# A change to a kernel

A Trainium2 kernel in Tile for eight cores. Each change is traced through the code before it is run; then its result is given, and at the end why.

## The inputs

From the reference program:

~~~python
kernel_name = 'mk_cond_resid_d4_seqx_r8_10d49c'
~~~

The reference program's inputs, by name, type and shape, before any split over the cores:

~~~text
x: bfloat16 [128, 32, 128]
cond_8: bfloat16 [128, 8]
L0_cond_skill_gate: bfloat16 [8, 128, 512]
L0_cond_skill_up: bfloat16 [8, 128, 512]
L0_cond_skill_down: bfloat16 [8, 512, 128]
L0_cond_shared_gate: bfloat16 [128, 512]
L0_cond_shared_up: bfloat16 [128, 512]
L0_cond_shared_down: bfloat16 [512, 128]
L1_cond_W_base: bfloat16 [128, 128]
L1_cond_b_base: bfloat16 [128]
L1_cond_As: bfloat16 [8, 16, 128]
L1_cond_Bs: bfloat16 [8, 128, 16]
L2_cond_weight: bfloat16 [8, 128, 128]
L2_cond_mask: bfloat16 [128, 128]
L2_cond_bias: bfloat16 [128]
L3_cond_W_up: bfloat16 [8, 256, 128]
L3_cond_b_up: bfloat16 [8, 256]
L3_cond_W_gate: bfloat16 [8, 256, 128]
L3_cond_b_gate: bfloat16 [8, 256]
L3_cond_W_down: bfloat16 [8, 128, 256]
L3_cond_b_down: bfloat16 [8, 128]
~~~

## The kernel

This version passes the check below.

~~~python
import concourse.bass as bass
from concourse.libnrt import CoreAddress, get_dma_mask_from_physical, logical_to_physical_core_id
from concourse import mybir
from concourse.dve_ops import TENSOR_MUL_SAT
BF = mybir.dt.bfloat16
F32 = mybir.dt.float32
AF = mybir.ActivationFunctionType
OP = mybir.AluOpType
AX = mybir.AxisListType
ET = mybir.EngineType
E, B = 8, 16
WD_ON_DVE = [2, 3, 13]
Z_ENGINE = "vvpvapvaapvvpavvpavpapvvpvvvpvvv"
ON_ACT = {'x2': [1, 1, 1, 1, 1], 'x3': [1, 1, 1, 1, 1], 'od': [1, 1, 1, 1, 1], 'mine': [1, 1, 1, 1, 1]}
BANKS = {'A': ['pg', 'pg', 'pg', 'pg', 'pg'], 'B': ['sel', 'sel', 'sel', 'sel', 'sel'], 'C': ['pu', 'pu', 'pu', 'pu', 'pu'], 'D': ['pg', 'pg', 'pg', 'pg', 'pg'], 'F': ['sel', 'sel', 'sel', 'sel', 'sel']}
GROUPS = [(0, 4), (4, 4), (8, 3), (11, 3), (14, 2)]
A8 = ("core_a", "core_b", "hbm")
def input_shard_spec():
    return {"x": (A8, None, None), "cond_8": (A8, None), "L3_cond_W_up": (A8, None, None),
            "L3_cond_W_gate": (A8, None, None), "L3_cond_W_down": (A8, None, None)}
def kernel(tc, ins, outs):
    nc = tc.nc
    with tc.sbuf_pool(name="sb", bufs=1) as sb, tc.sbuf_pool(name="wk", bufs=3) as wk, \
            tc.psum_pool(name="ps", bufs=1) as ps:
        body(tc, nc, ins, outs, sb, wk, ps)
def body(tc, nc, ins, outs, sb, wk, ps):
    pe, act, dve, pool, sp = nc.tensor, nc.scalar, nc.vector, nc.gpsimd, nc.sync
    def T(name, shape, dt=BF):
        return sb.tile(shape, dt, name=name)
    def P(name, shape, tag, dt=F32):
        return ps.tile(shape, dt, name=name, tag=tag, bufs={"pg": 3, "pu": 3, "sel": 2}[tag])
    def mm(out, lhsT, rhs, start=True, stop=True, **k):
        pe.matmul(out=out, lhsT=lhsT, rhs=rhs, start=start, stop=stop, **k)
    outer = tc.manual_schedule(engines={ET.PE, ET.SP})
    outer.__enter__()
    region = tc.manual_schedule(engines={ET.DVE, ET.Activation, ET.Pool})
    region.__enter__()
    cond = T("cond", [B, E])
    sp.dma_start(out=cond[:], in_=ins["cond_8"][:, :])
    x = T("x", [128, 4, 128])
    sp.dma_start(out=x[:], in_=ins["x"][:, :, :].rearrange("b (q j) d -> (b q) j d", j=4))
    act.preload_act_table(AF.Gelu_apprx_tanh)
    wb, as_, bs = T("wb", [128, 128]), T("as", [128, 128]), T("bs", [128, E, 16])
    gw, uw, dw = [], [], []
    for n in range(E + 1):
        gw.append(T(f"gw{n}", [128, 512]))
        uw.append(T(f"uw{n}", [128, 512]))
        dw.append(T(f"dw{n}", [128, 4, 128]))
    loads = {}
    def load_expert(n):
        g, u, d = [ins[f"L0_cond_shared_{k}"][:, :] if n == 0 else ins[f"L0_cond_skill_{k}"][n - 1] for k in ("gate", "up", "down")]
        loads["g", n] = sp.dma_start(out=gw[n][:], in_=g)
        loads["u", n] = sp.dma_start(out=uw[n][:], in_=u)
        sp.dma_start(out=dw[n][:], in_=d.rearrange("(p c) d -> p c d", c=4))
    w3u, w3g, w3d = T("w3u", [128, 2, 128]), T("w3g", [128, 2, 128]), T("w3d", [128, 256])
    w2, mk = T("w2", [128, 8, 128]), T("mk", [128, 128])
    sp.dma_start(out=w3u[:], in_=ins["L3_cond_W_up"][0].rearrange("(c h) d -> h c d", c=2))
    sp.dma_start(out=w3g[:], in_=ins["L3_cond_W_gate"][0].rearrange("(c h) d -> h c d", c=2))
    sp.dma_start(out=w3d[:], in_=ins["L3_cond_W_down"][0])
    sp.dma_start(out=bs[:], in_=ins["L1_cond_Bs"][:, :, :].rearrange("e o r -> o e r"))
    sp.dma_start(out=mk[:], in_=ins["L2_cond_mask"][:, :])
    bb, b2, bia = T("bb", [128, 1]), T("b2", [128, 1]), T("bia", [128, 640])
    dve.memset(bia[:], 0.0)
    load_expert(0)
    load_expert(1)
    for e in range(2, 4):
        load_expert(e)
    sp.dma_start(out=w2[:], in_=ins["L2_cond_weight"][:, :, :].rearrange("g (l o) t -> (g l) o t", l=16))
    for e in range(4, E + 1):
        load_expert(e)
    sp.dma_start(out=bb[:], in_=ins["L1_cond_b_base"][:].unsqueeze(1))
    sp.dma_start(out=b2[:], in_=ins["L2_cond_bias"][:].unsqueeze(1))
    sp.dma_start(out=bia[0:E, 0:256], in_=ins["L3_cond_b_up"][:, :])
    sp.dma_start(out=bia[0:E, 256:512], in_=ins["L3_cond_b_gate"][:, :])
    sp.dma_start(out=bia[0:E, 512:640], in_=ins["L3_cond_b_down"][:, :])
    wall, walld = T("wall", [128, 8, 512]), T("walld", [128, 8, 256])
    every = [T(f"every{g}", [16 * n, 8, 256]) for g, (_, n) in enumerate(GROUPS)]
    cctx = tc.collective(replica_groups=[list(range(8))], shared_outs=[wall[:], walld[:]] + [t[:] for t in every], sems=len(GROUPS) + 2)
    cc = cctx.__enter__()
    warm, ones = T("warm", [128, 128]), T("ones", [128, 512])
    od = [T(f"od{g}", [128, 96 + 16 * n]) for g, (_, n) in enumerate(GROUPS)]
    dve.memset(warm[:], 0.0)
    pwarm = P("pwarm", [128, 512], "sel")
    def keep_warm(n, out=pwarm):
        for _ in range(n):
            mm(out[:], warm[:], warm[:].unsqueeze(1).broadcast_to([128, 4, 128]))
    keep_warm(6)
    ident, identf = T("ident", [128, 128]), T("identf", [B, B], F32)
    pool.memset(ident[:], 0.0)
    pool.affine_select(out=ident[:], in_=ident[:], compare_op=OP.not_equal, fill=1.0, base=0, pattern=[[-1, 128]], channel_multiplier=1)
    tri = T("tri", [B, B])
    pool.memset(tri[:], 32.0)
    pool.affine_select(out=tri[:], in_=tri[:], compare_op=OP.is_ge, fill=0.0, base=0, pattern=[[1, B]], channel_multiplier=-1)
    iot = T("iot", [B, E], F32)
    pool.iota(iot[:], pattern=[[1, E]], base=0, channel_multiplier=0, allow_small_or_imprecise_dtypes=True)
    base = T("base", [1, E])
    pool.iota(base[:], pattern=[[512, E]], base=-32, channel_multiplier=0, allow_small_or_imprecise_dtypes=True)
    one, c32 = T("one", [1, B]), T("c32", [B, 1])
    pool.memset(one[:], 1.0)
    pool.memset(c32[:], 32.0)
    idw = T("idw", [B, 2, B], F32)
    for k in range(2):
        pool.tensor_scalar(out=idw[:, k], in0=ident[0:B, 0:B], scalar1=512.0 / (k + 1), scalar2=None, op0=OP.mult)
    pool.tensor_copy(out=identf[:], in_=ident[0:B, 0:B])
    xs = T("xs", [128, E, 512])
    pool.memset(xs[:, :, 0:32], 0.0)
    crep = T("crep", [B, E, 16])
    pool.tensor_copy(out=crep[:], in_=cond[:].unsqueeze(2).broadcast_to([B, E, 16]))
    pool.dma_start(out=wb[:], in_=ins["L1_cond_W_base"][:, :])
    pool.dma_start(out=as_[:], in_=ins["L1_cond_As"][:, :, :].rearrange("e r c -> (e r) c"))
    dl, ohtok = T("dl", [128, 16], F32), T("ohtok", [128, B, 32])
    dve.memset(ohtok[:], 0.0)
    dve.memset(ones[:], 1.0)
    for g, (_, n) in enumerate(GROUPS):
        dve.memset(od[g][:, 32 * n:], 0.0)
    dve.tensor_reduce(out=dl[:], in_=ident[:].rearrange("p (e l) -> p l e", e=E), axis=AX.X, op=OP.add)
    mx, mi = T("mx", [B, E]), T("mi", [B, E], mybir.dt.uint32)
    dve.max(out=mx[:], in_=cond[:])
    dve.max_index(out=mi[:], in_max=mx[:], in_values=cond[:])
    df, th, w12 = T("df", [B, 1], F32), T("th", [B, 1], F32), T("w12", [B, 2], F32)
    mif = T("mif", [B, 2], F32)
    dve.tensor_copy(out=mif[:], in_=mi[:, 0:2])
    dve.tensor_tensor(out=df[:], in0=mx[:, 0:1], in1=mx[:, 1:2], op=OP.subtract)
    oh = T("oh", [B, 2, E])
    dve.tensor_tensor(out=oh[:], in0=iot[:].unsqueeze(1).broadcast_to([B, 2, E]), in1=mif[:].unsqueeze(2).broadcast_to([B, 2, E]), op=OP.is_equal)
    act.activation(out=th[:], in_=df[:], func=AF.Tanh, scale=0.5)
    i16 = ident[0:B, 0:B]
    pcum = P("pcum", [B, E], "sel")
    mm(pcum[:], one[:], base[:], stop=False)
    mm(pcum[:], tri[:], oh[:, 0], start=False, stop=False)
    mm(pcum[:], tri[:], oh[:, 1], start=False)
    xt = T("xt", [128, 512])
    pxt = P("pxt", [128, 4, 128], "pg", BF)
    for j in range(4):
        pe.transpose(out=pxt[:, j], in_=x[:, j, :], identity=ident[:])
    pyc = P("pyc", [128, B], "pu")
    mm(pyc[:], crep[:].rearrange("b e l -> b (e l)"), i16)
    yc, yb, yc2 = T("yc", [128, B], F32), T("yb", [128, 16, B]), T("yc2", [128, B], F32)
    act.copy(out=xt[:].rearrange("p (q j) -> p j q", j=4), in_=pxt[:])
    act.copy(out=yc[:], in_=pyc[:])
    posf, junk = T("posf", [B, 2], F32), T("junk", [B, 2, E], F32)
    for k in range(2):
        dve.scalar_tensor_tensor(out=junk[:, k], in0=pcum[:], scalar=1.0, in1=oh[:, k], op0=OP.mult, op1=OP.mult, accum_out=posf[:, k:k + 1])
    prow = P("prow", [1, 72], "sel")
    mm(prow[:, 40:72], mif[:, 0:1], idw[:].rearrange("p k b -> p (k b)"))
    mm(prow[:, 32:40], c32[:], oh[:, 0], stop=False)
    mm(prow[:, 32:40], c32[:], oh[:, 1], start=False)
    for k in range(2):
        mm(prow[:, B * k:B * k + B], posf[:, k:k + 1], identf[:])
    dve.tensor_scalar(out=w12[:, 0:1], in0=th[:], scalar1=0.5, scalar2=0.5, op0=OP.mult, op1=OP.add)
    dve.tensor_scalar(out=w12[:, 1:2], in0=th[:], scalar1=-0.5, scalar2=0.5, op0=OP.mult, op1=OP.add)
    whl = T("whl", [B, 2, 2])
    dve.tensor_copy(out=whl[:, 0], in_=w12[:])
    dve.tensor_tensor(out=whl[:, 1], in0=w12[:], in1=whl[:, 0], op=OP.subtract)
    idx = T("idx", [1, 72], mybir.dt.int32)
    dve.tensor_copy(out=idx[:, 0:32], in_=prow[:, 0:32])
    dve.tensor_scalar(out=idx[:, 32:40], in0=prow[:, 32:40], scalar1=32.0, scalar2=None, op0=OP.max)
    dve.tensor_copy(out=idx[:, 40:72], in_=prow[:, 40:72])
    pw = P("pw", [128, 3, B], "sel")
    for k in range(2):
        for q in range(2):
            mm(pw[:, k], whl[:, q, k:k + 1].broadcast_to([B, 128]), i16, start=q == 0, stop=q == 1)
    mm(pw[0:E, 2], oh[:, 0], i16)
    p3 = P("p3", [128, 8, 128], "pu", BF)
    for c in range(2):
        pe.transpose(out=p3[:, c], in_=w3u[:, c], identity=ident[:])
        pe.transpose(out=p3[:, 2 + c], in_=w3g[:, c], identity=ident[:])
        pe.transpose(out=p3[:, 4 + c], in_=w3d[:, 128 * c:128 * c + 128], identity=ident[:])
    pe.transpose(out=p3[:, 6], in_=bs[:].rearrange("p e r -> p (e r)"), identity=ident[:])
    pe.transpose(out=p3[:, 7], in_=mk[:], identity=ident[:])
    mine3, mine3d, bsT, mkt = T("mine3", [128, 512]), T("mine3d", [128, 256]), T("bsT", [128, 128]), T("mkt", [128, 16, 8])
    act.copy(out=mine3[:], in_=p3[:, 0:4])
    act.copy(out=bsT[:], in_=p3[:, 6])
    def regs(engine, lo, hi, top):
        return nc.values_load_multi_w_load_instructions(idx[0:1, lo:hi], engines=[engine], min_val=0, max_val=top,
                                                        skip_runtime_bounds_check_because="slots and counts are computed above and bounded by 8 regions of 512 columns")[1]
    posv, posa, posp = regs(ET.DVE, 0, 32, 4064), regs(ET.Activation, 0, 32, 4064), regs(ET.Pool, 0, 32, 4064)
    region.__exit__(None, None, None)
    xsf = xs[:].rearrange("p e n -> p (e n)")
    moves = []
    for j in range(32):
        k, b = divmod(j, B)
        src = xt[:, 32 * b:32 * b + 32]
        n = (0, 2, 0, 1, 2, 0, 1, 2, 0, 0, 2)[j % 11]
        m = (dve.tensor_copy, act.copy, pool.tensor_copy)[n](out=xsf[:, bass.ds((posv, posa, posp)[n][j], 32)], in_=src)
        for o in moves:
            tc.declare_no_dep(m.ins, o.ins, reason="no two slots overlap")
        moves.append(m)
    region = tc.manual_schedule(engines={ET.DVE, ET.Activation, ET.Pool})
    region.__enter__()
    pool.tensor_tensor(out=wb[:], in0=wb[:], in1=ident[:], op=OP.add)
    pool.tensor_scalar(out=yc2[:], in0=yc[:], scalar1=2.0, scalar2=None, op0=OP.mult)
    pool.tensor_tensor(out=yb[:], in0=yc[:].unsqueeze(1).broadcast_to([128, 16, B]), in1=dl[:].unsqueeze(2).broadcast_to([128, 16, B]), op=OP.mult)
    bbf = T("bbf", [128, 2], F32)
    shp = {}
    def shapes(nm, et, eng):
        n = regs(et, 32, 40, 512)
        shp[nm] = [eng.shape_register(e) for e in range(E)]
        for h in range(2):
            eng.move_shape(shp[nm][4 * h:4 * h + 4], [[(1, v)] for v in n[4 * h:4 * h + 4]])
    shapes("pe", ET.PE, pe)
    dve.tensor_copy(out=mine3d[:], in_=p3[:, 4:6])
    dve.tensor_copy(out=mkt[:].rearrange("p l o -> p (l o)"), in_=p3[:, 7])
    shapes("dve", ET.DVE, dve)
    bsy = T("bsy", [128, B, 128])
    for q in range(4):
        pool.tensor_tensor(out=bsy[:, 4 * q:4 * q + 4], in0=bsT[:].unsqueeze(1).broadcast_to([128, 4, 128]),
                           in1=yc2[:, 4 * q:4 * q + 4].unsqueeze(2).broadcast_to([128, 4, 128]), op=OP.mult)
    cc.remote_dma_broadcast_einops(wall[:], mine3[:], remote_sem=cc.sems[-1], repeat="R p f -> S p R f")
    tc.add_manual_dep(cc.last_trigger.ins, loads["u", 3].ins.name, mybir.DependencyInfo(mybir.DependencyClass.Sync, mybir.DependencyReason.DATA), reason="weights that are used earlier come first")
    wk12, xb = T("wk12", [128, 2, B], F32), T("xb", [128, 512])
    m2t, lt = T("m2t", [128, B, 16, 8]), T("lt", [128, B, 128])
    pieces = {}
    def l_piece(q):
        p = pieces["l", q] = P("pl", [128, 4, 128], "sel")
        mm(p[:], wb[:], ident[:].unsqueeze(1).broadcast_to([128, 4, 128]), stop=False)
        mm(p[:], as_[:], bsy[:, 4 * q:4 * q + 4], start=False)
    def l_out(q):
        act.copy(out=lt[:, 4 * q:4 * q + 4], in_=pieces["l", q][:])
    def m2_piece(q):
        p = pieces["m", q] = P("psel", [128, 2, 16, B], "sel")
        for k in range(2):
            mm(p[:, k], w2[:, 2 * q + k, :], yb[:])
    def m2_out(q):
        dve.tensor_tensor(out=m2t[:, :, :, 2 * q:2 * q + 2].rearrange("p b l o -> p o l b"), in0=pieces["m", q][:],
                          in1=mkt[:, :, 2 * q:2 * q + 2].rearrange("p l o -> p o l").unsqueeze(3).broadcast_to([128, 2, 16, B]), op=OP.mult)
    wsu, wsd = [T(f"wsu{b}", [128, 512]) for b in range(B)], [T(f"wsd{b}", [128, 256]) for b in range(B)]
    ei = {}
    def ws_begin():
        cc.wait_inc(cc.sems[-1], 16, acquire=[wall[:]])
        ei[0], ei[1] = regs(ET.Pool, 40, 56, 3584), regs(ET.DVE, 40, 56, 3584)
    def wsd_begin():
        cc.wait_inc(cc.sems[-2], 16, acquire=[walld[:]])
        ei[2] = regs(ET.Pool, 56, 72, 1792)
    def ws(b):
        on_dve = b % 4 == 3
        (dve if on_dve else pool).tensor_copy(out=wsu[b][:], in_=wall[:].rearrange("p r f -> p (r f)")[:, bass.ds(ei[on_dve][b], 512)])
    def wsd_copy(b):
        on_dve = False
        (dve if on_dve else pool).tensor_copy(out=wsd[b][:], in_=walld[:].rearrange("p r f -> p (r f)")[:, bass.ds(ei[2 + on_dve][b], 256)])
    def send_d():
        cc.remote_dma_broadcast_einops(walld[:], mine3d[:], remote_sem=cc.sems[-2], repeat="R p f -> S p R f")
        tc.add_manual_dep(cc.last_trigger.ins, loads["g", E - 1].ins.name, mybir.DependencyInfo(mybir.DependencyClass.Sync, mybir.DependencyReason.DATA), reason="the experts' weights come first")
    ohs = T("ohs", [E, B])
    def small_out():
        act.copy(out=wk12[:], in_=pw[:, 0:2])
        act.copy(out=ohs[:], in_=pw[0:E, 2])
        pool.tensor_copy(out=ohtok[0:E], in_=ohs[:].unsqueeze(2).broadcast_to([E, B, 32]))
    def small_late():
        pool.tensor_copy(out=bbf[:, 0:1], in_=bb[:])
        pool.tensor_copy(out=bbf[:, 1:2], in_=b2[:])
    ys = T("ys", [128, E * 512])
    hx, py, pgs, pus, ges = {}, {}, {}, {}, {}
    def down(i):
        n, c = divmod(i, 4)
        if c == 0:
            py[n] = P("py", [128, 512], "sel")
            if n == 0:
                mm(py[0][:], ident[:], xt[:], stop=False)
        if n == 0:
            mm(py[0][:], dw[0][:, c, :], hx.pop(i)[:], start=False, stop=c == 3)
            return
        r = shp["pe"][n - 1]
        mm(py[n][:].shape_from_register(r), dw[n][:, c, :], hx.pop(i)[:].shape_from_register(r), start=c == 0, stop=c == 3)
    def y_out(n):
        if n == 0:
            act.copy(out=xb[:], in_=py[0][:])
            return
        d, a, y = shp["dve"][n - 1], shp["act"][n - 1], ys[:, 512 * (n - 1):512 * n]
        if n == E:
            dve.custom_op(TENSOR_MUL_SAT, out=y.shape_from_register(d), in0=ones[:].shape_from_register(d), in1=py[n][:].shape_from_register(d), s0=3.3e38, s1=-3.3e38)
        else:
            act.activation(out=y.shape_from_register(a), in_=py[n][:].shape_from_register(a), func=AF.Copy)
    def first(w, p, i):
        n, c = divmod(i, 4)
        if n == 0:
            return mm(p[:], w[0][:, c::4], xt[:])
        r = shp["pe"][n - 1]
        g = pe.matmul(out=p[:].shape_from_register(r), lhsT=w[n][:, c::4], rhs=xs[:, n - 1].shape_from_register(r), start=True, stop=True)
        if i == 4 and w is gw:
            for m in moves:
                tc.add_manual_dep(g.ins, m.ins.name, mybir.DependencyInfo(mybir.DependencyClass.Sync, mybir.DependencyReason.DATA), reason="all slots are filled")
    def gate(i):
        pgs[i] = P("pg", [128, 512], "pg")
        first(gw, pgs[i], i)
    def up(i):
        pus[i] = P("pu", [128, 512], "pu")
        first(uw, pus[i], i)
    def gelu(i):
        ges[i] = wk.tile([128, 512], BF, name="gx", bufs=10)
        if i < 4:
            act.activation(out=ges[i][:], in_=pgs.pop(i)[:], func=AF.Gelu_apprx_tanh)
        else:
            a = shp["act"][i // 4 - 1]
            act.activation(out=ges[i][:].shape_from_register(a), in_=pgs.pop(i)[:].shape_from_register(a), func=AF.Gelu_apprx_tanh)
        if i == 3:
            shapes("act", ET.Activation, act)
    def prod(i):
        hx[i] = wk.tile([128, 512], BF, name="hx", bufs=16)
        if i < 4:
            dve.tensor_tensor(out=hx[i][:], in0=ges.pop(i)[:], in1=pus.pop(i)[:], op=OP.mult)
        else:
            d = shp["dve"][i // 4 - 1]
            dve.custom_op(TENSOR_MUL_SAT, out=hx[i][:].shape_from_register(d), in0=ges.pop(i)[:].shape_from_register(d),
                          in1=pus.pop(i)[:].shape_from_register(d), s0=3.3e38, s1=-3.3e38)
    def ws_dve(q):
        if q == 0:
            ws_begin()
            for b in range(B):
                if b % 4 != 3:
                    ws(b)
            send_d()
            small_late()
        ws(4 * q + 3)
    kinds = {"g": gate, "u": up, "G": gelu, "H": prod, "d": down, "Y": y_out, "l": l_piece, "L": l_out, "m": m2_piece, "M": m2_out,
             "w": ws_dve, "s": lambda q: small_out()}
    script = ("g0 g1 g2 u0 G0 u1 G1 u2 H0 G2 g3 H1 g4 s0 u3 G3 g5 d0 H2 G4 G5 g6 u4 g7 H3 d1 G6 G7 g8 u5 d2 G8 H4 g9 H5 u6 g10 G9 d3 H6 G10 u7 g11 u8 l0 H7 Y0 H8 G11 "
              "g12 u9 L0 g13 u10 H9 m0 H10 g14 u11 G12 u12 M0 G13 l1 G14 H11 g15 g16 L1 H12 u13 g17 d4 H13 d5 u14 d6 u15 H14 G15 d7 u16 G16 m1 H15 G17 g18 H16 Y1 g19 "
              "u17 G18 u18 M1 l2 G19 H17 u19 L2 H18 m2 H19 M2 m3 g20 g21 g22 M3 u20 G20 u21 u22 G21 l3 G22 H20 g23 H21 g24 L3 g25 d8 H22 u23 d9 d10 u24 w0 d11 G23 "
              "u25 w1 G24 d12 d13 H23 G25 d14 g26 H24 d15 Y2 g27 G26 g28 H25 u26 G27 d16 u27 H26 G28 d17 g29 u28 H27 Y3 g30 d18 G29 g31 H28 u29 G30 d19 d20 H29 G31 "
              "u30 d21 g32 H30 Y4 g33 u31 g34 G32 d22 H31 d23 G33 u32 u33 G34 d24 H32 g35 d25 Y5 u34 H33 d26 G35 d27 H34 u35 d28 Y6 d29 H35 d30 d31 d32 w2 Y7 d33 d34 "
              "d35 w3 Y8")
    for w in script.split():
        kinds[w[0]](int(w[1:]))
    wsd_begin()
    act.preload_act_table(AF.Silu)
    n_g = len(GROUPS)
    ei[3] = regs(ET.DVE, 56, 72, 1792)
    z, x2, x3 = T("z", [128, B, 2, 32]), T("x2", [128, B, 32]), T("x3", [128, B, 32])
    s3, h3 = ([T(f"{m}{g}", [128, 2, 32 * n]) for g, (_, n) in enumerate(GROUPS)] for m in ("s3_", "h3_"))
    mine = [T(f"mine{g}", [16 * n, 256]) for g, (_, n) in enumerate(GROUPS)]
    def junk(n):
        keep_warm(n, P("junk_ps", [128, 512], "sel"))
    def scaled(i):
        b, k = divmod(i, 2)
        out, w, at = z[:, b, k], wk12[:, k, b:b + 1], B * k + b
        if Z_ENGINE[i] == "v":
            dve.tensor_scalar(out=out, in0=ys[:, bass.ds(posv[at], 32)], scalar1=w, scalar2=None, op0=OP.mult)
        elif Z_ENGINE[i] == "a":
            act.activation(out=out, in_=ys[:, bass.ds(posa[at], 32)], func=AF.Copy, scale=w)
        else:
            pool.tensor_tensor(out=out, in0=ys[:, bass.ds(posp[at], 32)], in1=w.broadcast_to([128, 32]), op=OP.mult)
    def wd(b):
        v = b in WD_ON_DVE
        (dve if v else pool).tensor_copy(out=wsd[b][:], in_=walld[:].rearrange("p r f -> p (r f)")[:, bass.ds(ei[2 + v][b], 256)])
    def add_bias(kind, g, out, in_, col):
        if ON_ACT[kind][g]:
            act.activation(out=out, in_=in_, func=AF.Identity, bias=bbf[:, col:col + 1])
        else:
            dve.tensor_scalar(out=out, in0=in_, scalar1=bbf[:, col:col + 1], scalar2=None, op0=OP.add)
    def copy(kind, g):
        return act.copy if ON_ACT[kind][g] else dve.tensor_copy
    class Tail:
        def __init__(self, g):
            self.g, (self.b0, self.n) = g, GROUPS[g]
            self.bs_ = range(self.b0, self.b0 + self.n)
            self.s = slice(self.b0, self.b0 + self.n)
            self.oh = ohtok[:, self.s].rearrange("p b n -> p (b n)")
        def bank(self, name, shape, w):
            return P(f"{name}_{self.g}", shape, BANKS[w][self.g])
        def bx(self):
            self.p2 = self.bank("p2", [128, self.n, 32], "A")
            for j, b in enumerate(self.bs_):
                mm(self.p2[:, j], lt[:, b], xb[:, 32 * b:32 * b + 32], start=j == 0, stop=False, skip_group_check=True)
        def bs(self):
            for j, b in enumerate(self.bs_):
                for k in range(2):
                    mm(self.p2[:, j], lt[:, b], z[:, b, k], start=False, stop=j == self.n - 1 and k == 1, skip_group_check=True)
        def x2(self):
            add_bias("x2", self.g, x2[:, self.s], self.p2[:], 0)
        def x3m(self):
            self.p3 = self.bank("p3", [128, self.n, 32], "B")
            mm(self.p3[:], ident[:], x2[:, self.s], stop=False, skip_group_check=True)
            for j, b in enumerate(self.bs_):
                mm(self.p3[:, j], m2t[:, b].rearrange("p l o -> p (l o)"), x2[:, b], start=False, stop=j == self.n - 1, skip_group_check=True)
        def x3(self):
            add_bias("x3", self.g, x3[:, self.s], self.p3[:], 1)
        def bias(self):
            self.pgu = self.bank("pgu", [128, 4, 128], "C")[:, :, 0:32 * self.n]
            for c in range(4):
                mm(self.pgu[:, c], bia[:, 128 * c:128 * c + 128], self.oh, start=c == 0, stop=False, skip_group_check=True)
        def up(self):
            for c in range(4):
                for j, b in enumerate(self.bs_):
                    mm(self.pgu[:, c, 32 * j:32 * j + 32], wsu[b][:, 128 * c:128 * c + 128], x3[:, b], start=False, stop=c == 3 and j == self.n - 1, skip_group_check=True)
        def silu(self):
            act.activation(out=s3[self.g][:], in_=self.pgu[:, 0:2], func=AF.Silu)
        def h(self):
            dve.tensor_tensor(out=h3[self.g][:], in0=s3[self.g][:], in1=self.pgu[:, 2:4], op=OP.mult)
        def down(self):
            self.pd = self.bank("pd", [128, self.n, 32], "D")
            mm(self.pd[:], ident[:], x3[:, self.s], start=True, stop=False, skip_group_check=True)
            mm(self.pd[:], bia[:, 512:640], self.oh, start=False, stop=False, skip_group_check=True)
            for j, b in enumerate(self.bs_):
                for c in range(2):
                    mm(self.pd[:, j], wsd[b][:, 128 * c:128 * c + 128], h3[self.g][:, c, 32 * j:32 * j + 32], start=False, stop=j == self.n - 1 and c == 1, skip_group_check=True)
        def od(self):
            copy("od", self.g)(out=od[self.g][:, 0:32 * self.n].rearrange("p (t m) -> p t m", t=2), in_=self.pd[:].rearrange("p b (n t) -> p t (b n)", t=2))
        def pf(self):
            m = 16 * self.n
            self.pf_ = self.bank("pf", [96, 256], "F")
            for t in range(2):
                mm(self.pf_[:, 128 * t:128 * t + 128], od[self.g][:, m * t:m * t + 96], ident[:])
        def mine(self):
            copy("mine", self.g)(out=mine[self.g][:], in_=self.pf_[0:16 * self.n])
    tails = [Tail(g) for g in range(n_g)]
    script = ("bx:1 wd:15 bx:2 bx:0 bias:1 wd:8 z:0 z:10 bias:2 z:1 z:2 z:4 bias:0 z:3 z:5 z:7 z:6 z:9 junk:2 z:14 z:8 z:15 z:12 bs:0 z:13 z:11 z:19 z:18 z:20 z:21 "
              "z:25 bs:1 x2:0 z:26 z:16 z:29 z:17 z:28 z:30 x3m:0 z:31 x2:1 z:24 z:23 bs:2 wd:7 wd:3 x3:0 wd:2 bx:4 x3m:1 wd:13 wd:0 x2:2 bs:4 z:22 up:0 z:27 x3:1 "
              "wd:1 x2:4 x3m:2 wd:5 up:1 silu:0 wd:6 x3:2 bx:3 bs:3 h:0 silu:1 wd:10 x3m:4 up:2 x2:3 wd:4 h:1 down:0 x3:4 wd:14 silu:2 x3m:3 down:1 od:0 wd:9 h:2 "
              "x3:3 bias:3 wd:12 od:1 pf:0 up:3 wd:11 mine:0 down:2 silu:3 pf:1 bias:4 od:2 up:4 h:3 mine:1 pf:2 silu:4 down:3 mine:2 h:4 od:3 down:4 pf:3 od:4 "
              "mine:3 pf:4 mine:4")
    for w in script.split():
        f, g = w.split(":")
        if f in ("z", "wd", "junk"):
            {"z": scaled, "wd": wd, "junk": junk}[f](int(g))
        else:
            getattr(tails[int(g)], f)()
    region.__exit__(None, None, None)
    outer.__exit__(None, None, None)
    o = outs[0][:, :, :].rearrange("(r b) (n t) d -> b n r (t d)", r=8, t=2)
    for arm in tc.SwitchCoreId([ET.Pool, ET.SP], n=128):
        chip = arm.logical - arm.logical % 8
        phys = [logical_to_physical_core_id(chip + r, arm.node_id_4) for r in range(8)]
        me, peer = phys[arm.logical % 8], CoreAddress.from_physical(phys[0])
        mask = get_dma_mask_from_physical(me, phys[0])
        for g in range(n_g):
            if arm.logical % 8 == 0:
                pool.tensor_copy(out=every[g][:, 0], in_=mine[g][:])
                continue
            cc.remote_dma(every[g][:, arm.logical % 8], mine[g][:], remote_sem=cc.sems[g], pid=peer.pnc, routing_id=peer.rid, dma_engine_mask=mask)
        if arm.logical % 8 == 0:
            total = sum(bin(get_dma_mask_from_physical(p, phys[0])).count("1") for p in phys[1:])
            for g, (b0, n) in enumerate(GROUPS):
                cc.wait_inc(cc.sems[g], total, acquire=[every[g][:]])
                for lo, hi in ((0, n),) if n < 4 else ((0, 2), (2, n)):
                    sp.dma_start(out=o[b0 + lo:b0 + hi].rearrange("b n r f -> (b n) r f"), in_=every[g][16 * lo:16 * hi])
    cctx.__exit__(None, None, None)
~~~

## The check

Each version is built for the chip and then run in the instruction-level simulator with its race detector on. The run must end, and the outputs must be finite and agree with the reference within bounds. A version can fail by a data race, a semaphore race, a deadlock, NaN or inf, wrong values, a read of memory that it has not written, or a refusal by the build. The simulator fills memory that was never written with NaN and refuses most reads of bytes that still belong to an earlier tile. Tile gives a tile its slot at its first write; tiles of one tag take their slots in the order in which the code first writes them, while other ready work may be reordered; a deadlock over slots is found when the kernel is built. The race detector takes semaphore waits and drains, with what follows from them, as order. Queue order serves between TensorE's matmuls and transposes, except in the row-tile case below; on another engine it does not order a compute instruction's write after an earlier compute instruction's read, whatever the distance. It also counts as data races, when nothing orders them, two engines on one PSUM bank and 32-partition quadrant, reads included; two matmuls from different row tiles of one tiling mode into one bank and quadrant; and two Pool instructions in which different Q7 cores both read or both write the same 16 partitions, the cores being counted from each operand's start partition. A wait on an engine's compute instruction covers its earlier compute instructions. Most reads of SBUF or PSUM bytes last written under another tensor's name are refused, padding included.

## Change 1, to the kernel above

~~~diff
--- before.py
+++ after.py
@@ -9,11 +9,11 @@
 AX = mybir.AxisListType
 ET = mybir.EngineType
 E, B = 8, 16
-WD_ON_DVE = [2, 3, 13]
-Z_ENGINE = "vvpvapvaapvvpavvpavpapvvpvvvpvvv"
-ON_ACT = {'x2': [1, 1, 1, 1, 1], 'x3': [1, 1, 1, 1, 1], 'od': [1, 1, 1, 1, 1], 'mine': [1, 1, 1, 1, 1]}
-BANKS = {'A': ['pg', 'pg', 'pg', 'pg', 'pg'], 'B': ['sel', 'sel', 'sel', 'sel', 'sel'], 'C': ['pu', 'pu', 'pu', 'pu', 'pu'], 'D': ['pg', 'pg', 'pg', 'pg', 'pg'], 'F': ['sel', 'sel', 'sel', 'sel', 'sel']}
-GROUPS = [(0, 4), (4, 4), (8, 3), (11, 3), (14, 2)]
+WD_ON_DVE = [0, 4, 10, 12, 14]
+Z_ENGINE = "vavavpvvpvapvpvavpvappapavpvppvv"
+ON_ACT = {'x2': [1, 0, 0, 0, 0], 'x3': [1, 1, 1, 1, 1], 'od': [1, 0, 1, 0, 1], 'mine': [1, 1, 1, 1, 1]}
+BANKS = {'A': ['sel', 'pu', 'pu', 'sel', 'sel'], 'B': ['pu', 'pu', 'pu', 'pu', 'pu'], 'C': ['pg', 'pg', 'sel', 'pg', 'pg'], 'D': ['pg', 'pu', 'pu', 'pu', 'pu'], 'F': ['sel', 'sel', 'sel', 'sel', 'sel']}
+GROUPS = [(0, 3), (3, 4), (7, 3), (10, 3), (13, 3)]
 A8 = ("core_a", "core_b", "hbm")
 def input_shard_spec():
     return {"x": (A8, None, None), "cond_8": (A8, None), "L3_cond_W_up": (A8, None, None),
@@ -404,10 +404,10 @@
         def mine(self):
             copy("mine", self.g)(out=mine[self.g][:], in_=self.pf_[0:16 * self.n])
     tails = [Tail(g) for g in range(n_g)]
-    script = ("bx:1 wd:15 bx:2 bx:0 bias:1 wd:8 z:0 z:10 bias:2 z:1 z:2 z:4 bias:0 z:3 z:5 z:7 z:6 z:9 junk:2 z:14 z:8 z:15 z:12 bs:0 z:13 z:11 z:19 z:18 z:20 z:21 "
-              "z:25 bs:1 x2:0 z:26 z:16 z:29 z:17 z:28 z:30 x3m:0 z:31 x2:1 z:24 z:23 bs:2 wd:7 wd:3 x3:0 wd:2 bx:4 x3m:1 wd:13 wd:0 x2:2 bs:4 z:22 up:0 z:27 x3:1 "
-              "wd:1 x2:4 x3m:2 wd:5 up:1 silu:0 wd:6 x3:2 bx:3 bs:3 h:0 silu:1 wd:10 x3m:4 up:2 x2:3 wd:4 h:1 down:0 x3:4 wd:14 silu:2 x3m:3 down:1 od:0 wd:9 h:2 "
-              "x3:3 bias:3 wd:12 od:1 pf:0 up:3 wd:11 mine:0 down:2 silu:3 pf:1 bias:4 od:2 up:4 h:3 mine:1 pf:2 silu:4 down:3 mine:2 h:4 od:3 down:4 pf:3 od:4 "
+    script = ("junk:2 bx:0 wd:1 bx:1 bias:0 wd:2 bx:2 z:4 bias:1 z:0 z:6 z:5 z:1 bx:3 z:2 bias:3 z:11 z:3 z:7 z:13 z:9 z:10 z:12 z:8 bs:0 z:19 z:14 z:20 z:16 z:15 "
+              "bs:1 z:17 z:18 x2:0 z:25 z:21 z:27 z:22 bs:2 z:23 x2:1 z:24 x3m:0 z:26 bx:4 wd:0 wd:5 x2:2 x3m:1 x3:0 bs:3 z:31 z:28 wd:4 x3m:2 x3:1 z:29 z:30 up:0 "
+              "x2:3 wd:6 x3:2 up:1 wd:10 silu:0 wd:12 wd:9 wd:14 bs:4 wd:3 h:0 x3m:3 silu:1 bias:2 x2:4 wd:7 x3:3 up:2 h:1 down:0 wd:11 silu:2 x3m:4 wd:13 down:1 "
+              "od:0 x3:4 h:2 wd:8 up:3 od:1 pf:0 wd:15 bias:4 silu:3 pf:1 mine:0 up:4 h:3 mine:1 down:2 silu:4 down:3 od:2 h:4 pf:2 od:3 down:4 mine:2 pf:3 od:4 "
               "mine:3 pf:4 mine:4")
     for w in script.split():
         f, g = w.split(":")
~~~

### Trace

1. The hunks, in order.
- `WD_ON_DVE`: DVE now copies `wsd[b]` for b = 0, 4, 10, 12, 14; Pool copies the rest.
- `Z_ENGINE`: the engine of each `z[:, b, k]`, which selects `posv`, `posa` or `posp`.
- `ON_ACT`: `x2` of groups 1 to 4 and `od` of groups 1 and 3 move to DVE.
- `BANKS`: PSUM tags of p2 (A), p3 (B), pgu (C) and pd (D). F stays on `sel`.
- `GROUPS`: (0,3), (3,4), (7,3), (10,3), (13,3). This sizes `every`, `od`, `s3`, `h3`, `mine`, the final loop and `acquire=[every[g][:]]`.
- `script`: the order of the tail, all of it within the manual schedules.

2. `GROUPS`: 3+4+3+3+3 = 16, and the starts 0, 3, 7, 10, 13 follow on, so every batch is covered once. There are still five groups, so `sems=len(GROUPS) + 2` is 7 as before. Free bytes: `every` is 4096 per tile whatever n is. `od` totals 5·96 + 16·16 columns as before, and `s3`, `h3` total the same. Space does not grow.

3. Does `od` still cover the reads of `pf`? For n = 3 the tile is [128,144], and the memset fills 96:144. The copy fills 0:96, and m = 48 gives reads 0:96 and 48:144. For n = 4 the tile is 160 wide, with the memset at 128:160 and reads 0:96 and 64:160. All bytes are written under `od`. `pf_` has 96 rows, and `mine` reads 48 or 64 of them. Closed.

4. `Z_ENGINE` has 32 characters: v 14, a 7, p 11. Register uses are by `at = B * k + b`, below 32. All three engines load indices 0 to 31 with `regs(..., 0, 32, 4064)`, so no index lacks a register on its new engine. Might the longer live set exceed the registers? Counting moves plus z uses, DVE goes from 23 distinct values to 22 and Pool from 16 to 17. In the tail DVE goes from 17 z + 3 wd to 14 + 5, and Pool from 9 + 13 to 11 + 11. The pressure hardly moves; the Trainium skill does not state a limit that these counts reach.

5. `wd` in the script: 1, 2, 0, 5, 4, 6, 10, 12, 9, 14, 3, 7, 11, 13, 8, 15, all sixteen once. For DVE `ei[2 + v]` is `ei[3] = regs(ET.DVE, 56, 72, 1792)`, loaded before the script. Both engines read `walld`, acquired in `wsd_begin()`. Needs: `down:0` wants 0, 1, 2; `down:1` wants 3 to 6, with `wd:3` before `h:0`; `down:2` wants 7, 8, 9, with `wd:8` before `up:3`; `down:3` wants 10, 11, 12; `down:4` wants 13, 14, 15. Each stands earlier in the script.

6. z before `bs`. Group 0 needs z 0–5 and group 1 needs z 6–13. Before `bs:0` the script has 4, 0, 6, 5, 1, 2, 11, 3, 7, 13, 9, 10, 12, 8, which is 0–13 complete. `bs:2` needs 14–19: 19, 14, 16, 15, 17, 18 stand before it. `bs:3` needs 20–25: 20, 25, 21, 22, 23, 24 are done. `bs:4` needs 26–31: 27, 26, 31, 28, 29, 30 are done. No z is read before its write.

7. The other producers. x2:g precedes x3m:g for all five, x3:g precedes up:g, and bias:g precedes up:g; the late `bias:2` still precedes `up:2`. h:g precedes down:g, down:g precedes od:g, od:g precedes pf:g, and pf:g precedes mine:g. bx:4 precedes bs:4. Closed.

8. Slots. In a manual schedule each engine follows the code, so a new tile deadlocks if all slots hold tiles whose last reader is written later and needs work that stands behind the new tile's first write on its engine.
- `sel` (2): junk, then p2_0, then p2_3 at `bx:3` (full). `x2:0` frees one before `bx:4` (p2_3, p2_4). `x2:3` frees one before `bias:2` (p2_4, pgu2). `x2:4` and `h:2` empty it before `pf:0`. pf_0 and pf_1 fill it, and `mine:0`, `mine:1` precede `pf:2`. Then `mine:2` precedes `pf:3`, and `mine:3` precedes `pf:4`.
- `pg` (3): pgu0, pgu1, pgu3 at `bias:3` (full). `h:0` and `h:1` precede `down:0`, which leaves pgu3 and pd_0. `od:0` precedes `bias:4`, which leaves pgu3 and pgu4.
- `pu` (3): p2_1, p2_2; `x2:1` before p3_0; `x2:2` before p3_1; `x3:0` before p3_2; all free by `x3:2`. Then p3_3, freed by `x3:3`; p3_4 and pd_1, freed by `x3:4` and `od:1`; pd_2 and pd_3, with `od:2` and `od:3` before `down:4`.
The earlier py tile 8 ends with `Y8` before the tail. No cycle is found.

9. Accumulation in shared banks. Each tile has its own bank. In `bias`, `start=c == 0` clears the bank's bits and c = 1..3 write other columns with clear bits. For n = 3, 96 of each 128 columns are written, and `silu` and `h` read the same slice `[:, :, 0:32 * self.n]`. The Trainium skill's PSUM page says first_mm clears bits over the whole bank; could an interleaved group clear pgu3 while it waits for `up:3`? The tiles between sit in other slots, so its bits remain. In `pf` both halves start, but neither accumulates later.

10. DVE forms. `x2` on DVE is `tensor_scalar` with one PSUM input, a [128,1] fp32 scalar from `bbf` and bf16 SBUF output, all from partition 0. `bbf` is written on Pool by `small_late()` in `w0`. `od` on DVE is `tensor_copy` out of PSUM; `"p b (n t) -> p t (b n)"` merges since 16·2 = 32. The PSUM page allows DVE PSUM reads and bars two PSUM tensor inputs; `h` has one PSUM input, the other being `s3`. Legal.

11. Bank conflicts. Could DVE reading p2_1 meet ACT or PE in that bank? Tile orders accesses within one tile's bank, and the next tile in a slot waits for the release. `s3`/`pgu` goes silu then h, with h dependent on s3. Pool never touches PSUM: z, `wd` and `every` read SBUF only. Pool operands all start at partition 0, so cores keep their own partitions.

12. The tail DMAs. `every[g]` has 48 or 64 partitions, and `mine[g]` matches. `total` counts mask bits and is independent of n. n = 4 is split (0,2), (2,4); n = 3 goes whole. Output rows `b0 + lo` cover 0–15. The waits and increments per semaphore are unaltered.

13. Values: the same sums are made. Moving z, x2 and od to other engines alters at most rounding, since each computes in fp32 and writes the same dtype.

14. No fault was found. The riskiest new access is the late `bias:2` on `sel`, which has only two slots. `x2:0` and `x2:3` free them in time, so p2_4 is the sole live tile there. The forecast is a pass.

Verdict before the run: it passes the check (chance of passing: 92 in 100).

### Result

The version passed the check.

## Why change 1 passed

A near version deadlocked:

~~~text
concourse.bass_interp.DeadlockException: Deadlock detected!
Tile junk_ps_1264 (needed by I-1265, InstMatmult from kernel.py::33) is waiting for a slot of tag 'sel' of pool 'ps' (bufs=2); all of that tag's slots are held by p2_0_1220, p2_3_1250.
If the tiles on a line above must be live at the same time, raise bufs= for their tag or give some of them another tag.
Core 0, ins I-1266, InstMatmult from kernel.py::33 deadlocked waiting for instruction I-1265, InstMatmult from kernel.py::33 to start in instruction I-1266
Core 0, ins I-1271, InstMatmult from kernel.py::33 deadlocked waiting for instruction I-1266, InstMatmult from kernel.py::33 to start in instruction I-1271
[cut]
~~~

From that version to this one:

~~~diff
--- before.py
+++ after.py
@@ -405,5 +405,5 @@
             copy("mine", self.g)(out=mine[self.g][:], in_=self.pf_[0:16 * self.n])
     tails = [Tail(g) for g in range(n_g)]
-    script = ("bx:0 wd:1 bx:1 bias:0 wd:2 bx:2 z:4 bias:1 z:0 z:6 z:5 z:1 bx:3 z:2 bias:3 z:11 z:3 z:7 z:13 junk:2 z:9 z:10 z:12 z:8 bs:0 z:19 z:14 z:20 z:16 z:15 "
+    script = ("junk:2 bx:0 wd:1 bx:1 bias:0 wd:2 bx:2 z:4 bias:1 z:0 z:6 z:5 z:1 bx:3 z:2 bias:3 z:11 z:3 z:7 z:13 z:9 z:10 z:12 z:8 bs:0 z:19 z:14 z:20 z:16 z:15 "
               "bs:1 z:17 z:18 x2:0 z:25 z:21 z:27 z:22 bs:2 z:23 x2:1 z:24 x3m:0 z:26 bx:4 wd:0 wd:5 x2:2 x3m:1 x3:0 bs:3 z:31 z:28 wd:4 x3m:2 x3:1 z:29 z:30 up:0 "
               "x2:3 wd:6 x3:2 up:1 wd:10 silu:0 wd:12 wd:9 wd:14 bs:4 wd:3 h:0 x3m:3 silu:1 bias:2 x2:4 wd:7 x3:3 up:2 h:1 down:0 wd:11 silu:2 x3m:4 wd:13 down:1 "
~~~

The place most easily broken is the two-slot PSUM tag `sel`. Change 1 sends `p2_0` and `p2_3` there through `BANKS['A']`, and `junk` takes a third tile of that tag. `p2_0` stays live from `bx:0` until its last reader, `x2:0`; `p2_3` from `bx:3` until `x2:3`. In this version `junk:2` opens the script, so its matmuls finish with their slot before `bx:0` and `bx:3` fill the tag.

The near version had `junk:2` after `z:13`, with both p2 tiles held and `bs:0` and `x2:0` still to come. Its message names that state: `junk_ps_1264` waits for `sel`, "held by p2_0_1220, p2_3_1250". The rule is that a tile takes its slot at its first write. PE runs in code order under `manual_schedule`, so `bs:0` stands behind the blocked matmul and `x2:0` never releases `p2_0`.

Later `sel` requests are met: `x2:0` precedes `bx:4`, `x2:3` precedes `bias:2`, and `x2:4` and `h:2` precede the `pf` tiles. In the unchanged kernel A lay on `pg`, so `junk:2` could stand in mid-script with no p2 tile on `sel`.

On a chip. No chip run of this version is shown, and a pass in the simulator leaves that open.

The trace in hindsight. The forecast was right. Step 8 decided it: it walks `sel` from "junk, then p2_0, then p2_3" and frees a slot before each later request, which is the very tag of the near version's message. Step 4 is right at "Pool from 9 + 13 to 11 + 11": the old `Z_ENGINE` has 9 p and the new one 11 p, and `WD_ON_DVE` leaves Pool 13 and then 11 of the `wd` copies. Step 2 is right that `od` keeps 5·96 + 16·16 columns. The pass settles step 4's register doubt for this build. Step 14 calls `bias:2` the riskiest access, though the near run shows the position of `junk:2` to be the tighter one.

To carry over. When a change moves PSUM tiles to another tag or reorders a manually scheduled script, walk each tag's slots through the script, scratch tiles such as the warm-up matmuls' included, and check that each slot's last reader stands before the next first write.
